# A change to a kernel

A Trainium2 kernel in Tile for eight cores. Each change is traced through the code before it is run; then its result is given, and at the end why.

## The inputs

From the reference program:

~~~python
kernel_name = 'mk_early_fusion_d1_tok_img1024_r4_7d7561'
~~~

The reference program's inputs, by name, type and shape, before any split over the cores:

~~~text
x: bfloat16 [32, 3, 224, 224]
txt: bfloat16 [32, 128, 256]
L0_tok_W_embed: bfloat16 [768, 256]
L0_tok_b_embed: bfloat16 [256]
L0_tok_pos_embed: bfloat16 [1, 196, 256]
L0_attn_Wq: bfloat16 [8, 32, 32]
L0_attn_Wk: bfloat16 [8, 32, 32]
L0_attn_Wv: bfloat16 [8, 32, 32]
L0_attn_W1: bfloat16 [256, 256]
L0_attn_W2: bfloat16 [256, 256]
L0_attn_gn_w: bfloat16 [256]
L0_attn_gn_b: bfloat16 [256]
L0_ffn_gate_w: bfloat16 [8, 256]
L0_ffn_w1: bfloat16 [8, 256, 1024]
L0_ffn_w2: bfloat16 [8, 1024, 256]
~~~

## The kernel

This version passes the check below.

~~~python
import ml_dtypes
import numpy as np
from concourse import bass, mybir
BF = mybir.dt.bfloat16
F32 = mybir.dt.float32
I32 = mybir.dt.int32
ALU = mybir.AluOpType
ACTF = mybir.ActivationFunctionType
AX = mybir.AxisListType
T = 108
NTOK = 324
K_SLOTS = 81
D = 256
E = 8
LN_EPS = 1e-5
GROUPS = [[0], [1], [2, 3]]
START = [0.0, 6.0, 22.0, 25.0]
WIN = 6
LEAD = 1.45
C_ID, C_BD, C_QG, C_KG, C_IOTA, C_MASK, C_SEL = 0, 128, 256, 904, 1552, 1876, 2524
C_END = 2740
I_TOK, I_HI, I_OR, I_LO, I_END = 0, 3, 51, 99, 180
def input_shard_spec():
    eight = ("core_a", "core_b", "hbm")
    return {"x": (eight, None, None, None), "txt": (eight, None, None)}
def _constants():
    heads = 8
    lin = np.linspace(np.log(1.0 / 512.0), np.log(1.0 / 32.0), heads)
    gam = (1.0 - np.exp(lin)).astype(np.float32).astype(np.float64)
    c = np.zeros((128, C_END), np.float64)
    c[:, C_ID : C_ID + 128] = np.eye(128)
    q = np.arange(128)
    c[:, C_BD : C_BD + 128] = (q[:, None] // 32) == (q[None, :] // 32)
    tok = np.arange(NTOK)
    for hf in range(2):
        h = hf * 4 + q // 32
        c[:, C_QG + hf * NTOK : C_QG + (hf + 1) * NTOK] = gam[h][:, None] ** tok[None, :]
        c[:, C_KG + hf * NTOK : C_KG + (hf + 1) * NTOK] = gam[h][:, None] ** -tok[None, :].astype(np.float64)
    c[:, C_IOTA : C_IOTA + NTOK] = tok[None, :] - 162
    slot = np.arange(E * K_SLOTS)
    c[:, C_MASK : C_MASK + E * K_SLOTS] = (q[:, None] % E) == (slot[None, :] // K_SLOTS)
    for i in range(2):
        c[8 * i : 8 * i + 8, C_SEL + i * T : C_SEL + (i + 1) * T] = 1.0
    return c.astype(np.float32).astype(ml_dtypes.bfloat16)
def _int_constants():
    c = np.zeros((T, I_END), np.int32)
    tok = np.arange(T)[:, None] + T * np.arange(3)[None, :]
    c[:, I_TOK : I_TOK + 3] = (tok - 162).astype(np.float32).view(np.int32)
    c[:, I_HI : I_HI + 48] = ~0x1FF
    c[:, I_OR : I_OR + 48] = np.repeat(511 - tok, 16, axis=1)
    c[:, I_LO : I_LO + K_SLOTS] = 0x1FF
    return c
def bcast(ap, dim, n):
    a = ap.unsqueeze(dim)
    shape = list(a.shape)
    shape[dim] = n
    return a.broadcast_to(shape)
def backwards(ap):
    (ps, pn), (s, n) = ap.ap
    return bass.AP(ap.tensor, ap.offset + s * (n - 1), [[ps, pn], [-s, n]])
def kernel(tc, ins, outs):
    nc = tc.nc
    out = outs[0]
    x, txt = ins["x"], ins["txt"]
    const_dram = nc.inline_tensor(_constants(), name="consts")
    iconst_dram = nc.inline_tensor(_int_constants(), name="iconsts")
    ident32_dram = nc.inline_tensor(np.eye(128, dtype=np.float32), name="ident32")
    V, A, P, G = nc.vector, nc.scalar, nc.tensor, nc.gpsimd
    from contextlib import ExitStack
    with ExitStack() as st:
        cp = st.enter_context(tc.sbuf_pool(name="cp", bufs=1))
        wk = st.enter_context(tc.sbuf_pool(name="wk", bufs=2))
        gp = st.enter_context(tc.sbuf_pool(name="gp", bufs=2))
        sm = st.enter_context(tc.sbuf_pool(name="sm", bufs=3))
        pp = st.enter_context(tc.psum_pool(name="pp", bufs=8))
        def bank(dt=F32):
            return pp.tile([128, 512 if dt == F32 else 1024], dt, tag="bank", name="bank")
        con = cp.tile([128, C_END], BF, name="con")
        wemb = cp.tile([96, 8, D], BF, name="wemb")
        xs = [None] * 4
        hs = [None] * 4
        def load_x(b):
            t = wk.tile([96, 3136 + 640], BF, name="xt", tag="xt")
            G.memset(t[:, 3136:], 0.0)
            for gi in range(2):
                for c in range(3):
                    w = 224 - 8 * gi
                    dst = t[48 * gi + 16 * c : 48 * gi + 16 * c + 16, 0:3136].rearrange("p (y w) -> p y w", y=14)
                    src = x[b, c, :, 8 * gi :].rearrange("(y p) w -> p y w", p=16)
                    nc.sync.dma_start(out=dst[:, :, 0:w], in_=src)
            xs[b] = t
        def load_txt(b):
            h = cp.tile([T, 3, D], BF, name=f"h{b}")
            nc.sync.dma_start(out=h[88:108, 1], in_=txt[b, 0:20, :])
            nc.sync.dma_start(out=h[:, 2], in_=txt[b, 20:128, :])
            hs[b] = h
        we = ins["L0_tok_W_embed"].rearrange("(cp g i) e -> g cp i e", g=2, i=8)
        for gi in range(2):
            nc.scalar.dma_start(out=wemb[48 * gi : 48 * gi + 48], in_=we[gi])
        load_x(0)
        pos = cp.tile([T, 2, D], BF, name="pos")
        pe = ins["L0_tok_pos_embed"]
        nc.scalar.dma_start(out=pos[:, 0], in_=pe[0, 0:T, :])
        nc.scalar.dma_start(out=pos[0:88, 1], in_=pe[0, T:196, :])
        nc.scalar.dma_start(out=con[:], in_=const_dram[:, :])
        bemb = cp.tile([T, D], BF, name="bemb")
        G.dma_start(out=bemb[:], in_=ins["L0_tok_b_embed"][:].unsqueeze(0).broadcast_to([T, D]))
        V.tensor_add(pos[:, 0], pos[:, 0], bemb[:])
        V.tensor_add(pos[0:88, 1], pos[0:88, 1], bemb[0:88])
        def load_w(name, src, shape, q):
            t = cp.tile(shape, BF, name=name)
            q.dma_start(out=t[:], in_=src)
            return t
        qkv = []
        for nm in ("Wq", "Wk", "Wv"):
            qkv.append(
                load_w(nm, ins["L0_attn_" + nm].rearrange("(f h) d e -> (h d) f e", f=2), [128, 2, 32], G)
            )
        wq, wkk, wv = qkv
        w1g = load_w("w1g", ins["L0_attn_W1"].rearrange("(f p) e -> p f e", p=128), [128, 2, D], G)
        w2f = load_w("w2f", ins["L0_attn_W2"].rearrange("(f p) e -> p f e", p=128), [128, 2, D], G)
        gate8 = load_w("gate8", ins["L0_ffn_gate_w"][:, :], [E, D], G)
        gn16 = cp.tile([128, 2, 2], BF, name="gn16")
        G.dma_start(out=gn16[:, 0], in_=ins["L0_attn_gn_w"].rearrange("(f p) -> p f", p=128))
        G.dma_start(out=gn16[:, 1], in_=ins["L0_attn_gn_b"].rearrange("(f p) -> p f", p=128))
        ident32 = cp.tile([128, 128], F32, name="ident32")
        G.dma_start(out=ident32[:], in_=ident32_dram[:, :])
        icon = cp.tile([T, I_END], I32, name="icon")
        G.dma_start(out=icon[:], in_=iconst_dram[:, :])
        mhalf = cp.tile([T, 8], F32, name="mhalf")
        G.memset(mhalf[:], -0.5)
        ebase = cp.tile([T, 24], F32, name="ebase")
        G.memset(ebase[:], float(np.float32(np.e)))
        topws = []
        for i in range(2):
            t = cp.tile([48, 162], F32, name=f"topw{i}")
            G.memset(t[:], 0.0)
            topws.append(t)
        gn = cp.tile([128, 2, 2], F32, name="gn")
        G.tensor_scalar(gn[:], gn16[:], 2.0, None, op0=ALU.mult)
        w2g = cp.tile([128, 2, D], BF, name="w2g")
        V.tensor_scalar(w2g[:], w2f[:], 0.5, None, op0=ALU.mult)
        load_txt(0)
        load_x(1)
        load_txt(1)
        w1s = cp.tile([128, E, 2, 1024], BF, name="w1s")
        w2s = cp.tile([128, E, 8, D], BF, name="w2s")
        def load_expert(e):
            nc.sync.dma_start(out=w1s[:, e], in_=ins["L0_ffn_w1"][e].rearrange("(f p) n -> p f n", p=128))
            nc.sync.dma_start(out=w2s[:, e], in_=ins["L0_ffn_w2"][e].rearrange("(f p) n -> p f n", p=128))
        ident = con[:, C_ID : C_ID + 128]
        bd = con[:, C_BD : C_BD + 128]
        iota = con[0:T, C_IOTA : C_IOTA + NTOK]
        qgam = con[:, C_QG : C_QG + 2 * NTOK].rearrange("p (f n) -> p f n", f=2)
        kgam = con[:, C_KG : C_KG + 2 * NTOK].rearrange("p (f n) -> p f n", f=2)
        wT = cp.tile([32, 2, 2, 128], BF, name="wT")
        ps = bank(BF)
        for i, w in enumerate((wq, wkk)):
            for f in range(2):
                P.transpose(ps[0:32, (i * 2 + f) * 128 : (i * 2 + f + 1) * 128], w[:, f, :], ident)
        V.tensor_copy(wT[:].rearrange("p a b c -> p (a b c)"), ps[0:32, 0:512])
        abd = cp.tile([128, 2, 128], BF, name="abd")
        ps = bank()
        for f in range(2):
            P.matmul(ps[:, f * 128 : (f + 1) * 128], lhsT=wT[:, 0, f], rhs=wT[:, 1, f], start=True, stop=True)
        V.tensor_mul(abd[:], ps[:, 0:256].rearrange("p (f n) -> p f n", f=2), bcast(bd, 1, 2))
        vsum = cp.tile([128, 2], F32, name="vsum")
        V.tensor_reduce(vsum[:], wv[:], axis=AX.X, op=ALU.add)
        V.tensor_scalar_mul(vsum[:], vsum[:], 1.0 / 32.0)
        wvc = cp.tile([128, 2, 32], BF, name="wvc")
        V.tensor_sub(wvc[:], wv[:], bcast(vsum[:], 2, 32))
        wvbd = cp.tile([128, 2, 128], BF, name="wvbd")
        for f in range(2):
            V.tensor_mul(
                wvbd[:, f].rearrange("p (h e) -> p h e", h=4),
                bd.rearrange("p (h e) -> p h e", h=4),
                bcast(wvc[:, f], 1, 4),
            )
        gwT = cp.tile([128, 2, E], BF, name="gwT")
        ps = bank(BF)
        for f in range(2):
            P.transpose(ps[:, f * 8 : f * 8 + 8], gate8[:, f * 128 : (f + 1) * 128], ident[0:E, 0:E])
        V.tensor_copy(gwT[:].rearrange("p f e -> p (f e)"), ps[:, 0:16])
        def featmajor(tag):
            t = wk.tile([128, 2, 344], BF, name=tag, tag=tag)
            G.memset(t[:, :, NTOK:], 0.0)
            return t
        def transposed(src):
            t = featmajor("xT")
            ps = bank(BF)
            for f in range(2):
                for c in range(3):
                    P.transpose(
                        ps[:, f * NTOK + c * T : f * NTOK + (c + 1) * T],
                        src[:, c, f * 128 : (f + 1) * 128],
                        ident[0:T, 0:T],
                    )
            A.copy(t[:, :, 0:NTOK], ps[:, 0 : 2 * NTOK].rearrange("p (f n) -> p f n", f=2))
            return t
        def layernorm(src, dst):
            stt = sm.tile([T, 3, 6], F32, name="bnst", tag="bnst")
            mv = sm.tile([T, 3, 2], F32, name="mv", tag="mv")
            rstd = sm.tile([T, 3], F32, name="rstd", tag="rstd")
            for c in (2, 0, 1):
                V.bn_stats(stt[:, c], src[:, c])
            for c in (2, 0, 1):
                V.bn_aggr(mv[:, c], stt[:, c])
            G.tensor_scalar(rstd[:], mv[:, :, 1], LN_EPS, None, op0=ALU.add)
            G.tensor_tensor(rstd[:], rstd[:], mhalf[:, 0:3], op=ALU.pow)
            yield 2.8
            for c in range(3):
                V.tensor_scalar(
                    dst[:, c], src[:, c], mv[:, c, 0:1], rstd[:, c : c + 1], op0=ALU.subtract, op1=ALU.mult
                )
            yield 1.0
        att = {}
        def attention(b):
            xt, h = xs[b], hs[b]
            ps = bank()
            for c in range(2):
                for i in range(8):
                    o = 16 * T * c + i
                    P.matmul(
                        ps[:, c * D : (c + 1) * D],
                        lhsT=xt[:, o : o + 16 * 127 + 1 : 16],
                        rhs=wemb[:, i],
                        start=i == 0,
                        stop=False,
                    )
                n = T if c == 0 else 88
                P.matmul(ps[:, c * D : (c + 1) * D], lhsT=ident[0:n], rhs=pos[0:n, c], start=False, stop=True)
            A.copy(h[:, 0], ps[0:T, 0:D])
            V.tensor_copy(h[0:88, 1], ps[0:88, D : 2 * D])
            yield 3.0
            xn = wk.tile([T, 3, D], BF, name="xn", tag="xn")
            yield from layernorm(h, xn)
            xT = transposed(xn)
            yield 1.5
            xq = wk.tile([128, 2, NTOK], BF, name="xq", tag="xq", bufs=1)
            V.tensor_mul(xq[:], xT[:, :, 0:NTOK], qgam)
            xk = featmajor("xk")
            G.tensor_tensor(xk[:, :, 0:NTOK], xT[:, :, 0:NTOK], kgam, op=ALU.mult)
            qT = featmajor("qT")
            for f in range(2):
                ps = bank()
                P.matmul(ps[:, 0:NTOK], lhsT=abd[:, f], rhs=xq[:, f], start=True, stop=True)
                A.copy(qT[:, f, 0:NTOK], ps[:, 0:NTOK])
            yield 0.8
            v = wk.tile([T, 3, D], BF, name="v", tag="v")
            for cs in ((0, 1), (2,)):
                ps = bank()
                for c in cs:
                    for f in range(2):
                        P.matmul(
                            ps[:, (c % 2) * D + f * 128 : (c % 2) * D + (f + 1) * 128],
                            lhsT=xk[:, f, c * T : c * T + 128],
                            rhs=wvbd[:, f],
                            start=True,
                            stop=True,
                        )
                n = len(cs)
                if n == 2:
                    A.copy(v[:, 0:2].rearrange("p c d -> p (c d)"), ps[0:T, :])
                else:
                    V.tensor_copy(v[:, 2], ps[0:T, 0:D])
            yield 0.6
            pT = wk.tile([T, 24 * T + 20], BF, name="pT", tag="pT")
            G.memset(pT[:, 24 * T :], 0.0)
            def blk(r, c, f):
                return (r * 6 + c * 2 + f) * T
            for cs in ((0, 1), (2,)):
                pss = [bank() for _ in range(4)]
                for ci, c in enumerate(cs):
                    for f in range(2):
                        for r in range(4):
                            P.matmul(
                                pss[r][:, (ci * 2 + f) * T : (ci * 2 + f + 1) * T],
                                lhsT=xT[32 * r : 32 * r + 32, f, c * T : c * T + 128],
                                rhs=qT[32 * r : 32 * r + 32, f, c * T : (c + 1) * T],
                                start=True,
                                stop=True,
                                tile_position=(32 * r, 0),
                            )
                nblk = 2 * len(cs)
                for r in range(4):
                    dst = pT[:, blk(r, cs[0], 0) : blk(r, cs[0], 0) + nblk * T]
                    A.copy(dst, pss[r][0:T, 0 : nblk * T])
                    d3 = dst.rearrange("p (k n) -> p k n", k=nblk)
                    G.affine_select(
                        d3, d3, [[0, nblk], [1, T]], ALU.is_ge, 0.0, base=0, channel_multiplier=-1
                    )
                yield 0.8
            th = wk.tile([128, 2, NTOK], BF, name="th", tag="th", bufs=1)
            sl = wk.tile([128, 2, NTOK], BF, name="sl", tag="sl")
            for f in range(2):
                ps = bank()
                for kf in range(2):
                    P.matmul(
                        ps[:, 0:NTOK],
                        lhsT=w1g[:, kf, f * 128 : (f + 1) * 128],
                        rhs=xT[:, kf, 0:NTOK],
                        start=kf == 0,
                        stop=kf == 1,
                    )
                A.activation(th[:, f], ps[:, 0:NTOK], ACTF.Tanh, scale=0.5)
                V.scalar_tensor_tensor(sl[:, f], th[:, f], 1.0, ps[:, 0:NTOK], op0=ALU.add, op1=ALU.mult)
            sbd = wk.tile([128, 2, 2, 128], BF, name="sbd", tag="sbd")
            pst = bank()
            for f in range(2):
                for s in range(2):
                    for c in range(s + 1):
                        P.matmul(
                            pst[:, (f * 2 + s) * 128 : (f * 2 + s + 1) * 128],
                            lhsT=xn[:, c, f * 128 : (f + 1) * 128],
                            rhs=v[:, c, f * 128 : (f + 1) * 128],
                            start=c == 0,
                            stop=c == s,
                        )
            V.tensor_mul(
                sbd[:].rearrange("p a b n -> p (a b) n"), pst[:].rearrange("p (k n) -> p k n", k=4), bcast(bd, 1, 4)
            )
            yield 2.5
            rc = wk.tile([T, 3 * D], BF, name="rc", tag="rc")
            sq = wk.tile([T, 3 * D], BF, name="sq", tag="sq", bufs=1)
            for cs in ((0, 1), (2,)):
                ret = bank()
                for c in cs:
                    for f in range(2):
                        o = (c % 2) * D + f * 128
                        if c:
                            P.matmul(
                                ret[:, o : o + 128],
                                lhsT=qT[:, f, c * T : c * T + 128],
                                rhs=sbd[:, f, c - 1],
                                start=True,
                                stop=False,
                                skip_group_check=True,
                            )
                        for r in range(4):
                            p0 = blk(r, c, f)
                            P.matmul(
                                ret[:, o + 32 * r : o + 32 * r + 32],
                                lhsT=pT[:, p0 : p0 + 128],
                                rhs=v[:, c, f * 128 + 32 * r : f * 128 + 32 * r + 32],
                                start=c == 0,
                                stop=True,
                                skip_group_check=True,
                            )
                n = len(cs) * D
                A.activation(sq[:, cs[0] * D : cs[0] * D + n], ret[0:T, 0:n], ACTF.Square)
                A.copy(rc[:, cs[0] * D : cs[0] * D + n], ret[0:T, 0:n])
            yield 2.2
            ss = sm.tile([T, 24], F32, name="ss", tag="ss")
            V.tensor_reduce(ss[:], sq[:].rearrange("p (k n) -> p k n", n=32), axis=AX.X, op=ALU.add)
            yield 0.9
            V.tensor_scalar(ss[:], ss[:], 1.0 / 32.0, LN_EPS, op0=ALU.mult, op1=ALU.add)
            yield 0.25
            rs = sm.tile([T, 24], F32, name="rs", tag="rs")
            tmp = sm.tile([T, 24], F32, name="rtmp", tag="rtmp")
            V.tensor_scalar(rs[:].bitcast(I32), ss[:].bitcast(I32), -0.5, 1597463007.0, op0=ALU.mult, op1=ALU.add)
            yield 0.25
            for _ in range(2):
                V.tensor_mul(tmp[:], rs[:], rs[:])
                yield 0.25
                V.scalar_tensor_tensor(tmp[:], tmp[:], -0.5, ss[:], op0=ALU.mult, op1=ALU.mult)
                yield 0.25
                V.scalar_tensor_tensor(rs[:], tmp[:], 1.5, rs[:], op0=ALU.add, op1=ALU.mult)
                yield 0.25
            rn = wk.tile([T, 3, D], BF, name="rn", tag="rn", bufs=1)
            V.tensor_mul(
                rn[:].rearrange("p c (h n) -> p (c h) n", n=32),
                rc[:].rearrange("p (k n) -> p k n", n=32),
                bcast(rs[:], 2, 32),
            )
            yield 1.0
            oT = featmajor("oT")
            prt = bank(BF)
            rT = wk.tile([128, 2, NTOK], BF, name="rT", tag="rT", bufs=1)
            for f in range(2):
                for c in range(3):
                    P.transpose(
                        prt[:, f * NTOK + c * T : f * NTOK + (c + 1) * T],
                        rn[:, c, f * 128 : (f + 1) * 128],
                        ident[0:T, 0:T],
                    )
                A.activation(
                    rT[:, f], prt[:, f * NTOK : (f + 1) * NTOK], ACTF.Identity,
                    bias=gn[:, 1, f : f + 1], scale=gn[:, 0, f : f + 1],
                )
                V.tensor_tensor(oT[:, f, 0:NTOK], sl[:, f], rT[:, f], op=ALU.add)
            yield 2.0
            for cs in ((0, 1), (2,)):
                ph = bank()
                for c in cs:
                    o = (c % 2) * D
                    P.matmul(ph[:, o : o + D], lhsT=ident[0:T], rhs=h[:, c], start=True, stop=False)
                    for f in range(2):
                        P.matmul(
                            ph[:, o : o + D], lhsT=oT[:, f, c * T : c * T + 128], rhs=w2g[:, f],
                            start=False, stop=f == 1,
                        )
                n = len(cs)
                if n == 2:
                    A.copy(h[:, 0:2].rearrange("p c d -> p (c d)"), ph[0:T, :])
                else:
                    V.tensor_copy(h[:, 2], ph[0:T, 0:D])
            yield 2.0
            xn2 = gp.tile([T, 3, D], BF, name="xn2", tag="xn2", bufs=3)
            yield from layernorm(h, xn2)
            xT2 = transposed(xn2)
            yield 1.5
            pz = bank()
            for c in range(3):
                for f in range(2):
                    P.matmul(
                        pz[:, c * E : (c + 1) * E],
                        lhsT=xT2[:, f, c * T : c * T + 128],
                        rhs=gwT[:, f],
                        start=f == 0,
                        stop=f == 1,
                    )
            z = pz[0:T, 0:24].rearrange("p (c e) -> p c e", e=E)
            mx = sm.tile([T, 3], F32, name="mx", tag="mx")
            V.tensor_reduce(mx[:], z, axis=AX.X, op=ALU.max)
            zz = sm.tile([T, 3, E], F32, name="zz", tag="zz", bufs=4)
            V.tensor_sub(zz[:], z, bcast(mx[:], 2, E))
            zf = zz[:].rearrange("p c e -> p (c e)")
            G.tensor_tensor(zf, ebase[:], zf, op=ALU.pow)
            yield 5.5
            V.tensor_reduce(mx[:], zz[:], axis=AX.X, op=ALU.add)
            yield 0.25
            V.reciprocal(mx[:], mx[:])
            yield 0.25
            V.tensor_mul(zz[:], zz[:], bcast(mx[:], 2, E))
            yield 0.25
            V.tensor_scalar(zf, zf, 1e-30, None, op0=ALU.max)
            yield 0.25
            att[b] = (xn2, zz)
        dis = {}
        def route(gi):
            g = GROUPS[gi]
            n = len(g) * E
            key = sm.tile([T, 3, n], F32, name="key", tag="key", bufs=2)
            for i, b in enumerate(g):
                V.tensor_tensor(
                    key[:, :, i * E : (i + 1) * E].bitcast(I32),
                    att[b][1][:].bitcast(I32),
                    icon[:, I_HI : I_HI + 24].rearrange("p (c e) -> p c e", e=E),
                    op=ALU.bitwise_and,
                )
            yield 0.25
            V.tensor_tensor(
                key[:].bitcast(I32),
                key[:].bitcast(I32),
                icon[:, I_OR : I_OR + 48].rearrange("p (c e) -> p c e", c=3)[:, :, 0:n],
                op=ALU.bitwise_or,
            )
            yield 0.3
            ps = bank()
            for c in range(3):
                P.transpose(ps[0:n, c * T : (c + 1) * T], key[:, c], ident32[0:T, 0:T])
            w = topws[gi % 2]
            A.copy(w[0:n], ps[0:n, 0:162])
            V.tensor_copy(w[32 : 32 + n], ps[0:n, 162:NTOK])
            yield 1.5
            m = gp.tile([48, 88], F32, name="m", tag="m")
            for r in range(11):
                m8 = m[:, 8 * r : 8 * r + 8]
                V.max(m8, w[:])
                yield 0.4
                if r < 10:
                    V.match_replace(w[:], m8, w[:], -1.0)
                    yield 0.4
            rb = gp.tile([16, K_SLOTS], F32, name="rb", tag="rb")
            V.tensor_copy(rb[0:n], backwards(m[32 : 32 + n, 0:K_SLOTS]))
            yield 0.3
            V.tensor_tensor(rb[0:n], rb[0:n], m[0:n, 0:K_SLOTS], op=ALU.max)
            yield 0.3
            lo = gp.tile([16, 2, K_SLOTS], I32, name="lo", tag="lo")
            V.tensor_tensor(lo[0:n, 0], rb[0:n].bitcast(I32), icon[0:n, I_LO : I_LO + K_SLOTS], op=ALU.bitwise_and)
            V.tensor_tensor(
                lo[0:n, 1],
                rb[0:n].bitcast(I32),
                bcast(icon[0:n, I_HI : I_HI + 1], 1, K_SLOTS).squeeze(2),
                op=ALU.bitwise_and,
            )
            yield 0.3
            gib = gp.tile([16, 2, K_SLOTS], BF, name="gib", tag="gib")
            V.tensor_scalar(gib[0:n, 0], lo[0:n, 0], -1.0, 349.0, op0=ALU.mult, op1=ALU.add)
            V.tensor_copy(gib[0:n, 1], lo[0:n, 1].bitcast(F32))
            yield 0.3
            zt = gp.tile([16, 2, E * K_SLOTS], BF, name="zt", tag="zt", bufs=1)
            for k in range(2):
                V.tensor_tensor(
                    zt[0:n, k].rearrange("p (e j) -> p e j", e=E),
                    bcast(gib[0:n, k], 1, E),
                    con[0:n, C_MASK : C_MASK + E * K_SLOTS].rearrange("p (e j) -> p e j", e=E),
                    op=ALU.mult,
                )
            yield 0.6
            for i, b in enumerate(g):
                xn2 = att[b][0]
                sel = con[0:n, C_SEL + i * T : C_SEL + (i + 1) * T]
                ib = gp.tile([T, E * K_SLOTS], BF, name="ib", tag="ib", bufs=1)
                for a in range(2):
                    ps = bank()
                    P.matmul(ps[0:T, 0:324], lhsT=sel, rhs=zt[0:n, 0, a * 324 : (a + 1) * 324], start=True, stop=True)
                    A.copy(ib[:, a * 324 : (a + 1) * 324], ps[0:T, 0:324])
                ps = bank()
                for k in range(2):
                    for w6 in range(WIN):
                        o = k * WIN + w6
                        P.matmul(
                            ps[0:T, o : o + 1], lhsT=zt[0:n, k, w6 * T : (w6 + 1) * T], rhs=sel[:, 0:1],
                            start=True, stop=True,
                        )
                col = gp.tile([T, 2 * WIN], F32, name="col", tag="col")
                V.tensor_copy(col[:], ps[0:T, 0 : 2 * WIN])
                yield 1.3
                s = gp.tile([T, 3, E * K_SLOTS], BF, name="onehot", tag="onehot", bufs=1)
                for c in range(3):
                    V.tensor_scalar(
                        s[:, c], ib[:], icon[:, I_TOK + c : I_TOK + c + 1].bitcast(F32), None, op0=ALU.is_equal
                    )
                yield 1.0
                gt = gp.tile([T, WIN * NTOK + 20], BF, name="gt", tag="gt", bufs=3)
                G.memset(gt[:, WIN * NTOK :], 0.0)
                xin = gp.tile([128, 2, E, K_SLOTS], BF, name="xin", tag="xin", bufs=3)
                for a in range(2):
                    for f in range(2):
                        ps = bank()
                        for c in range(3):
                            P.matmul(
                                ps[:, 0:324],
                                lhsT=xn2[:, c, f * 128 : (f + 1) * 128],
                                rhs=s[:, c, a * 324 : (a + 1) * 324],
                                start=c == 0,
                                stop=c == 2,
                            )
                        A.copy(xin[:, f, a * 4 : a * 4 + 4].rearrange("p e j -> p (e j)"), ps[:, 0:324])
                        yield 0.4
                dis[b] = (gt, xin)
                for w6 in range(WIN):
                    V.tensor_scalar(
                        gt[:, w6 * NTOK : (w6 + 1) * NTOK], iota, col[:, w6 : w6 + 1], col[:, WIN + w6 : WIN + w6 + 1],
                        op0=ALU.is_equal, op1=ALU.mult,
                    )
                    yield 0.1
        def ffn(b):
            gt, xin = dis[b]
            h2 = hs[b]
            y = gp.tile([T, WIN, D], BF, name="y", tag="y", bufs=1)
            yT = gp.tile([128, 2, E * K_SLOTS + 20], BF, name="yT", tag="yT")
            G.memset(yT[:, :, E * K_SLOTS :], 0.0)
            def up(e, hT, q):
                ps = bank()
                for k in range(4):
                    fo = q * 4 + k
                    for f in range(2):
                        P.matmul(
                            ps[:, k * K_SLOTS : (k + 1) * K_SLOTS],
                            lhsT=w1s[:, e, f, fo * 128 : (fo + 1) * 128],
                            rhs=xin[:, f, e],
                            start=f == 0,
                            stop=f == 1,
                        )
                A.activation(hT[:, q * 4 * K_SLOTS : (q + 1) * 4 * K_SLOTS], ps[:, 0 : 4 * K_SLOTS], ACTF.Gelu)
            def down(e, hT):
                ps = bank()
                for f in range(2):
                    for fo in range(8):
                        P.matmul(
                            ps[:, f * K_SLOTS : (f + 1) * K_SLOTS],
                            lhsT=w2s[:, e, fo, f * 128 : (f + 1) * 128],
                            rhs=hT[:, fo * K_SLOTS : (fo + 1) * K_SLOTS],
                            start=fo == 0,
                            stop=fo == 7,
                        )
                A.copy(
                    yT[:, :, e * K_SLOTS : (e + 1) * K_SLOTS],
                    ps[:, 0 : 2 * K_SLOTS].rearrange("p (f j) -> p f j", f=2),
                )
            def flip(w6):
                ps = bank(BF)
                for f in range(2):
                    P.transpose(ps[:, f * 128 : (f + 1) * 128], yT[:, f, w6 * T : w6 * T + 128], ident)
                V.tensor_copy(y[:, w6], ps[0:T, 0:D])
            flips = {2: 0, 3: 1, 4: 2, 6: 3, 7: 4, 8: 5}
            prev = None
            for e in range(E + 2):
                hT = None
                if e < E:
                    hT = wk.tile([128, E * K_SLOTS], BF, name="hT", tag="hT", bufs=3)
                    up(e, hT, 0)
                    yield 0.35
                    up(e, hT, 1)
                    yield 0.35
                if prev is not None:
                    down(e - 1, prev)
                    yield 0.66
                if e - 1 in flips:
                    flip(flips[e - 1])
                    yield 0.13
                prev = hT
            outt = gp.tile([T, 3, D], BF, name="outt", tag="outt")
            ov = out[:, :, :].rearrange("(r b) (c p) d -> p r b c d", r=8, c=3)
            for c in range(3):
                po = bank()
                for w6 in range(WIN):
                    o = w6 * NTOK + c * T
                    P.matmul(po[:, 0:D], lhsT=gt[:, o : o + 128], rhs=y[:, w6], start=w6 == 0, stop=w6 == WIN - 1)
                V.tensor_tensor(outt[:, c], po[0:T, 0:D], h2[:, c], op=ALU.add)
                yield 0.8
                recv = gp.tile([T, 8, D], BF, name="recv", tag="recv")
                with tc.collective(replica_groups=[list(range(8))], shared_outs=[recv[:]], sems=1) as cc:
                    (rs,) = cc.sems
                    inc = cc.remote_dma_broadcast_einops(recv[:], outt[:, c], remote_sem=rs, repeat="R p f -> S p R f")
                    cc.wait_inc(rs, inc, acquire=[recv[:]])
                nc.sync.dma_start(out=ov[:, :, b, c], in_=recv[:])
        now = {}
        done = {}
        streams = {}
        for b in range(4):
            streams[("A", b)] = attention(b)
            now[("A", b)] = START[b]
        routed = set()
        def launch(key, t):
            kind, k = key
            if kind == "A":
                for gi, g in enumerate(GROUPS):
                    if k in g and all(("A", b) in done for b in g):
                        streams[("R", gi)] = route(gi)
                        now[("R", gi)] = max(done[("A", b)] for b in g)
            else:
                if kind == "R":
                    routed.update(GROUPS[k])
                for b in range(4):
                    if b in routed and ("F", b) not in now and (b == 0 or ("F", b - 1) in done):
                        streams[("F", b)] = ffn(b)
                        now[("F", b)] = max(t, done.get(("F", b - 1), 0.0))
                        break
        Eng = mybir.EngineType
        loads = {4.0: [("x", 2)], 10.0: [("x", 3)], 12.0: [("e", e) for e in range(E)]}
        with tc.tile_pool(name='none', bufs=1) if False else ExitStack():
            while streams:
                key = min(streams, key=lambda k: (now[k], k))
                for t in sorted(loads):
                    if t <= now[key]:
                        for kind, k in loads.pop(t):
                            if kind == "e":
                                load_expert(k)
                            else:
                                load_x(k)
                                load_txt(k)
                try:
                    d = next(streams[key])
                    busy = any(k[0] != "F" for k in streams)
                    now[key] += d * (LEAD if key[0] == "F" and busy else 1.0)
                except StopIteration:
                    done[key] = now[key]
                    del streams[key]
                    launch(key, now[key])
~~~

## The check

Each version is built for the chip and then run in the instruction-level simulator with its race detector on. The run must end, and the outputs must be finite and agree with the reference within bounds. A version can fail by a data race, a semaphore race, a deadlock, NaN or inf, wrong values, a read of memory that it has not written, or a refusal by the build. The simulator fills memory that was never written with NaN and refuses most reads of bytes that still belong to an earlier tile. Tile gives a tile its slot at its first write; tiles of one tag take their slots in the order in which the code first writes them, while other ready work may be reordered; a deadlock over slots is found when the kernel is built.

## Change 1, to the kernel above

~~~diff
--- before.py
+++ after.py
@@ -14,7 +14,7 @@
 E = 8
 LN_EPS = 1e-5
 GROUPS = [[0], [1], [2, 3]]
-START = [0.0, 6.0, 22.0, 25.0]
+START = [0.0, 10.0, 20.0, 22.0]
 WIN = 6
 LEAD = 1.45
 C_ID, C_BD, C_QG, C_KG, C_IOTA, C_MASK, C_SEL = 0, 128, 256, 904, 1552, 1876, 2524
~~~

### Trace

1. The diff has one hunk. `START = [0.0, 6.0, 22.0, 25.0]` becomes `[0.0, 10.0, 20.0, 22.0]`. No shape, operand, semaphore or pool size changes. The values feed `now[("A", b)] = START[b]`, so `min(streams, ...)` picks the generators in another order. What moves is the code position of first writes for the rotating tags: `xt`, `xT`, `xn`, `sq`, `xn2`, `bank` and the rest.

2. Offsets of `attention` from its start, by summing yields: embed 0; layernorm statistics 3.0; `xn` written 5.8; `xT` 6.8; `qT` 8.3; `v` 9.1; `pT` 9.7 and 10.5; `sl`/`sbd` 11.3; `ret` 13.8; `ss` 16.0; `rn` 18.9; `oT` 19.9; residual 21.9; statistics 23.9; `xn2` written 26.7; `xT2` 27.7; `pz` 29.2; end 35.7. The four streams now run 0–35.7, 10–45.7, 20–55.7 and 22–57.7.

3. Are the two-slot attention tags still served? `xn` lives 5.8–11.3: streams 2 and 3 write at 25.8 and 27.8, after streams 0 and 1 last read at 11.3 and 21.3. `qT` (8.3–13.8), `sl` (11.3–19.9), `rc` (13.8–18.9) and `oT` (19.9–21.9) also have at most two live. These close by `bufs=2`.

4. Does `xT` block? Stream 2 holds one slot 26.8–31.3, stream 0's `xT2` the other 27.7–29.2, and stream 3 writes at 28.8. It must wait for stream 0's `pz` matmuls at 29.2. Stream 3's bank is first written by `P.transpose(...)` from its own `xn`, so it needs no `xT` slot and does not stop later banks. `pz` gets a bank, the slot comes free, and the copy follows. A delay only.

5. Does `sq` with `bufs=1` block? Stream 2 writes at 33.8 and reduces at 36.0; stream 3 writes at 35.8. Stream 2's `V.tensor_reduce(ss[:], sq[:]...)` needs no bank and its `ss` has three slots, so it can run ahead. Again only a delay. `mv` and `rstd` need three at 25.0 and have `bufs=3`.

6. `xn2` has `bufs=3`, yet four are made, and each lives until its route reads it: `lhsT=xn2[:, c, f * 128 : (f + 1) * 128]`. First writes: stream 0 at 26.7, stream 1 at 36.7, stream 2 at 46.7, stream 3 at 22 + 26.7 = 48.7. The fourth needs one of the first three released. When does that happen?

7. Route 0 starts at `done[("A", 0)]` = 35.7; `d` is stretched only for keys "F". Its offsets: key transpose 0.55; top-k loop from 2.05, with 21 yields of 0.4, to 10.45; `rb`, `lo` and `gib` to 11.65; `zt` 11.65; `ib` 12.25; one-hot 13.55; gather matmuls 14.55, 14.95, 15.35, 15.75. In absolute time, `ib` is at 47.95, one-hot at 49.25 and the gathers at 50.25 to 51.45. Stream 0's `xn2` is therefore last read at 51.45, after the fourth write at 48.7. Route 1 begins only at 45.7 and gathers near 60; route 2 needs stream 3 itself. No earlier release exists.

8. Can the gather run ahead, as in steps 4 and 5? Stream 3's next chunk, at 49.7, calls `transposed(xn2)`, whose `ps = bank(BF)` is first written by `P.transpose` reading stream 3's own `xn2`. That bank cannot be first written before the fourth `xn2` exists. Route 0's first gather takes `ps = bank()` at 50.25, later in code on the same tag. Since tiles of one tag are first written in code order, that gather waits for the transpose. The transpose waits for the `xn2` write, that write for a slot, and the slot for route 0's gathers. The cycle is closed, and eight banks do not open it: order, not count, binds.

9. Is that new? Previously stream 3 wrote `xn2` at 25 + 26.7 = 51.7, just after the last gather at 51.45. The start of 25.0 kept exactly this margin; 22.0 moves the write three units earlier.

10. Remaining places: loads at 4.0, 10.0 and 12.0 still precede the embeds at 20 and 22, so `xs[2]` and `xs[3]` are set; `zz` has `bufs=4`. The dataflow of values is unaltered, so no wrong number arises. The fault that is certain on every schedule is the `xn2`/`bank` cycle, met while the build allocates slots. The forecast is a deadlock.

Verdict before the run: it deadlocks (chance of passing: 4 in 100).

### Result

The version deadlocked.

~~~text
concourse.bass_interp.DeadlockException: Deadlock detected!
Tile gt_2063 (needed by I-2064, InstMemset from kernel.py::527) is waiting for a slot of tag 'gt' (without tag= or offset=, a tile's tag is its name) of pool 'gp' (bufs=3); all of that tag's slots are held by gt_1341, gt_1621, gt_1918.
Tile yT_2391 (needed by I-2392, InstMemset from kernel.py::554) is waiting for a slot of tag 'yT' (without tag= or offset=, a tile's tag is its name) of pool 'gp' (bufs=2); all of that tag's slots are held by yT_1388, yT_1938.
Tile xn2_1238 (needed by I-1308, InstTensorScalarPtr from kernel.py::212) is waiting for a slot of tag 'xn2' (without tag= or offset=, a tile's tag is its name) of pool 'gp' (bufs=3); all of that tag's slots are held by xn2_1030, xn2_1215, xn2_688.
If the tiles on a line above must be live at the same time, raise bufs= for their tag or give some of them another tag.
Core 0, ins I-1332, InstMatmult from kernel.py::193 deadlocked waiting for instruction I-1308, InstTensorScalarPtr from kernel.py::212 to complete in instruction I-1332
Core 0, ins I-1333, InstMatmult from kernel.py::193 deadlocked waiting for instruction I-1309, InstTensorScalarPtr from kernel.py::212 to complete in instruction I-1333
Core 0, ins I-1333, InstMatmult from kernel.py::193 deadlocked waiting for instruction I-1332, InstMatmult from kernel.py::193 to start in instruction I-1333
Core 0, ins I-1334, InstMatmult from kernel.py::193 deadlocked waiting for instruction I-1332, InstMatmult from kernel.py::193 to start in instruction I-1334
Core 0, ins I-1335, InstMatmult from kernel.py::193 deadlocked waiting for instructi
~~~

## Trying a fix

Step 8. Tile xn2_1238 is stream 3's; I-1308 writes it, and the transpose I-1332 waits for I-1308. The slots are held by xn2_1030, xn2_1215 and xn2_688, likely stream 0's being xn2_688. A fourth slot ends the wait and keeps START; gt and yT likely wait downstream.

~~~diff
--- before.py
+++ after.py
@@ -406,5 +406,5 @@
                     V.tensor_copy(h[:, 2], ph[0:T, 0:D])
             yield 2.0
-            xn2 = gp.tile([T, 3, D], BF, name="xn2", tag="xn2", bufs=3)
+            xn2 = gp.tile([T, 3, D], BF, name="xn2", tag="xn2", bufs=4)
             yield from layernorm(h, xn2)
             xT2 = transposed(xn2)
~~~

Four xn2 tiles are made, so with four slots none waits for a gather, and the transpose gets its bank in turn. The fourth gt and xin come at 76.75, after stream 0's last read near 71.7. The risk is space: the slot adds 1536 bytes per partition. The printed tiles then total about 212,288 of about 212,800 bytes with 32-byte padding, so the fit is narrow and a miscount could bring a refusal. Chance of passing: 84 in 100.

The patched version passed the check.

The run confirms that a fourth slot ends the wait with `START` kept; nothing was run on a chip. It does not confirm the exact space total, only that the build accepts it. The patch cures the fault for the check, adds no order and keeps the whole change. It gives up 1536 bytes per partition, most of the roughly 2,000 that were free before the patch; about 500 are left.

## Why change 1 failed

The deciding rule comes from the check's text: tiles of one tag are first written in code order. A late gather therefore queues for its `bank` tile behind a transpose that cannot start, even with banks free. Before the change the fourth write of `xn2` came after route 0's last gather in the code, by 51.7 against 51.45, so `bufs=3` could serve four tiles. The bound that closes this cycle is one unit looser than that margin: it closes only when a gather's bank also comes after stream 3's transpose, which stands 1.0 after the write. Here the transpose is at 49.7, ahead of all four gathers.

On a chip. The build stops while the instructions are being ordered, so no program exists and nothing reaches a chip.

The trace in hindsight. Steps 6 to 8 decided the verdict and hold: the count of `xn2` tiles, the code position of the gathers, and the shared `bank` tag.

The passing run of the patched version bears out steps 4 and 5 as well: with `START` unchanged, the waits of `xT` and `sq` are only delays. It also shows that the `gt` and `yT` waits needed no mending of their own, since their `bufs` were left alone. No second fault showed.

To carry over. When a change shifts the start times of interleaved generators, recompute for each rotating tag the code position of the first write that needs a used slot and of the last read that frees it. If the freeing read comes later, check whether it needs a tile of a shared tag queued behind work that depends on the blocked write.
